# A change to a kernel

A Trainium2 kernel in raw Bass. Each change is traced through the code before it is run; then its result is given, and at the end why.

## The inputs

From the reference program:

~~~python
kernel_name = 'mk_conv_preact_d2_conv_nchw64_2e1203'
~~~

The reference program's inputs, by name, type and shape:

~~~text
x: float32 [8, 64, 256, 256]
L0_conv_weights1: float32 [64, 64, 32, 32]
L0_conv_weights2: float32 [64, 64, 32, 32]
L1_conv_Wq: float32 [64, 64]
L1_conv_bq: float32 [64]
L1_conv_Wk: float32 [64, 64]
L1_conv_bk: float32 [64]
L1_conv_Wv: float32 [64, 64]
L1_conv_bv: float32 [64]
L1_conv_Wo: float32 [8, 64]
L1_conv_bo: float32 [8]
~~~

## The kernel

This version passes the check below. Parts that the changes do not touch are left out, as marked.

~~~python
from contextlib import ExitStack
import concourse.bass as bass
import numpy as np
from concourse import mybir
F32 = mybir.dt.float32
I32 = mybir.dt.int32
U32 = mybir.dt.uint32
ALU = mybir.AluOpType
ACT = mybir.ActivationFunctionType
AX = mybir.AxisListType
P = 128
B, C, H, W = 8, 64, 256, 256
MODES = 32
KH = 2 * MODES
R = 4
GP = 512
J = GP // P
GROUPS = H * W // GP
GROUP_BITS = GROUPS.bit_length() - 1
NG = J * R
SEG = GROUPS // 4
TURN = 8
RX = 8
RR = 4
RP = 4
EPS = 1e-5
KV = 2 * C
QO = C + 2 * R
C_DR = 0
C_DC = C_DR + 2 * KH
C_DH = C_DC + 2 * MODES
C_DW = C_DH + 2 * P
C_ID = C_DW + W
C_GX = C_ID + P
C_GY = C_GX + NG
C_GM = C_GY + GROUPS + 1
C_END = C_GM + P
def shape_constants():
    t = np.zeros((P, C_END), np.float64)
    kh = np.concatenate([np.arange(MODES), np.arange(H - MODES, H)])
    kw = np.arange(MODES)
    p = np.arange(P)
    def weight(k, n):
        return np.where((k == 0) | (k == n - 1), 1.0, 2.0)
    def cosine(a, b, n):
        return np.cos(np.pi * ((a * b) % (2 * (n - 1))) / (n - 1))
    for j in range(2):
        h = 2 * p + j
        t[:, C_DR + j * KH:C_DR + (j + 1) * KH] = weight(h, H)[:, None] * cosine(h[:, None], kh[None, :], H)
        t[0:KH, C_DH + j * P:C_DH + (j + 1) * P] = weight(kh, H)[:, None] * cosine(kh[:, None], h[None, :], H)
        w = P * j + p
        t[:, C_DC + j * MODES:C_DC + (j + 1) * MODES] = weight(w, W)[:, None] * cosine(w[:, None], kw[None, :], W)
    t[0:MODES, C_DW:C_DW + W] = weight(kw, W)[:, None] * cosine(kw[:, None], np.arange(W)[None, :], W)
    t[KH:2 * KH, C_DH:C_DW] = t[0:KH, C_DH:C_DW]
    t[MODES:2 * MODES, C_DW:C_ID] = t[0:MODES, C_DW:C_ID]
    t[:, C_ID:C_ID + P] = np.eye(P)
    px = J * p[:, None] + np.arange(J)[None, :]
    t[:, C_GX:C_GX + NG] = np.repeat(px % W, R, axis=1)
    s = np.arange(GROUPS + 1) % GROUPS
    t[:, C_GY:C_GY + GROUPS + 1] = (GP // W) * s[None, :] + (J * p // W)[:, None]
    c = np.arange(C)
    same = (c[:, None] // 2 == c[None, :] // 2) / (2.0 * H * W)
    t[0:C, C_GM:C_GM + P] = np.concatenate([same, same], axis=1)
    return t.astype(np.float32)
def batches(eng, body):
    body(0, 0)
    with eng.Fori(0, (B - 2) // 2) as i:
        body(2 * i + 1, 1)
        body(2 * i + 2, 0)
    body(B - 1, 1)
def slots(eng, body, first=False, last=False, count=SEG):
    turns = count // TURN
    lo, hi = (1 if first else 0), (turns - 1 if last else turns)
    if first:
        for u in range(TURN):
            body(u, u)
    with eng.Fori(lo, hi) as t:
        for u in range(TURN):
            body(TURN * t + u, u)
    if last:
        for u in range(TURN):
            body(TURN * (turns - 1) + u, u)
def uses(s, u, ring):
    return (s - u) // TURN * (TURN // ring) + u // ring + 1
def is_end(s):
    return isinstance(s, int) and s == SEG
def reached(s, lag):
    return not isinstance(s, int) or s >= lag
def value(eng, v):
    return v if isinstance(v, int) else eng.to_reg(v)
def at_least(eng, sem, value):
    if isinstance(value, int) and value <= 0:
        return
    eng.wait_ge(sem, value)
def spectral_conv_and_sampled_attention(nc, x, w1, w2, Wq, bq, Wk, bk, Wv, bv, Wo, bo, consts, out):
    ctx = ExitStack()
    with ctx:
        def sb(name, shape, dt=F32):
            return ctx.enter_context(nc.sbuf_tensor(name, shape, dt))
        def sem(name):
            return ctx.enter_context(nc.semaphore(name))
        def sems(name, n):
            return [sem(f"{name}{i}") for i in range(n)]
        x1 = nc.dram_tensor("x1", (B * GROUPS, C, GP), F32, kind="Internal").ap()
        tab = [nc.dram_tensor(f"kv_rows{i}", (H * W, KV), F32, kind="Internal").ap() for i in range(2)]
# ... lines 106 to 114 left out
        ident = cst[:, C_ID:C_GX]
        gridx = cst[:, C_GX:C_GY]
        gridy = cst[:, C_GY:C_GM]
# ... lines 118 to 125 left out
        wqo = sb("wqo", [C + 1, 2, QO])
        xg = sb("xg", [C + 1, RX, GP])
        qs = sb("qs", [P, RR, J * C])
        idx = sb("idx", [P, RR, NG], U32)
        pos = sb("pos", [P, 2, NG])
        posi = sb("posi", [P, 2, NG], I32)
        posr = sb("posr", [P, 2, NG])
        above = sb("above", [P, 2, NG])
        rows = sb("rows", [P, RR, NG, KV])
        prod = sb("prod", [P, NG, C])
        pv = prod
        ysum = sb("ysum", [P, J, C])
        score = sb("score", [P, NG])
        xa = sb("xa", [P, RP, 2, GP])
        T1 = sb("T1", [P, 2, KH, C])
        T1s = sb("T1s", [P, 2, 2, C])
        wm = sb("wm", [P, 2, C, 2 * MODES])
        xds = sb("xds", [P, 2, MODES, 2])
        ofs = sb("ofs", [C, 2, MODES])
        V = sb("V", [MODES, C, 2, MODES])
        Vs = sb("Vs", [2 * MODES, 2, KH])
        x1o = sb("x1o", [P, 2, 2, GP])
        xd = sb("xd", [C + 1, 2, 4, GP])
        kvs = sb("kvs", [P, 2, 4, J * KV])
        Us = kvs[:, 0, 0:2, 0:W]
        bn = sb("bn", [P, C, 6])
        bnv = bn[:, :, :].rearrange("p c (e k) -> p c e k", e=2)
        msq = sb("msq", [P, C, 2])
        msqs = sb("msqs", [P, C])
        st = sb("st", [P, 2 * C])
# ... lines 156 to 162 left out
        meanc = norm[0:C, 0:C]
        def bank(name):
            return ctx.enter_context(nc.psum_tensor(name, [P, 512], F32))
        ps_qo = [bank("ps_qo0"), bank("ps_qo1")]
        ps_y = bank("ps_y")
        ps_m = bank("ps_m")
        ps_a = bank("ps_a")
        ps_b = [bank(f"ps_b{i}") for i in range(3)]
        PM_SUM, PM_GS, PM_MB, PM_W = 0, 4, 64, 128
        q = ps_a[:, 0:J * C]
        attn = ps_a[:, J * C:J * C + NG]
        consts_loaded = sem("consts_loaded")
        weights_loaded = sem("weights_loaded")
        memsets_done = sem("memsets_done")
        w_transposed = sem("w_transposed")
        w_copied = sem("w_copied")
        xg_loaded = sems("xg_loaded", RX)
        qo_ready = sem("qo_ready")
        q_copied = sem("q_copied")
        pos_step = sem("pos_step")
        idx_ready = sem("idx_ready")
        gathered = [sems(f"gathered{u}_", 2) for u in range(RR)]
        prod_done = sem("prod_done")
        score_ready = sem("score_ready")
        attn_ready = sem("attn_ready")
        q_staged = sem("q_staged")
        pv_done = sem("pv_done")
        y_summed = sem("y_summed")
        y_ready = sem("y_ready")
# ... lines 192 to 216 left out
        kv_stored = sems("kv_stored", 2)
# ... lines 218 to 222 left out
        norm_ready = sem("norm_ready")
        wn_ready = sem("wn_ready")
        wkvqo_ready = sem("wkvqo_ready")
        STAT_STEPS = 11
        def lead(eng):
            eng.wait_ge(consts_loaded, 16)
        block = ctx.enter_context(nc.Block())
        @block.sync
        def _(sp):
            sp.dma_start(cst[:, :], consts).then_inc(consts_loaded, 16)
            for i, (w, b) in enumerate(((Wk, bk), (Wv, bv), (Wq, bq))):
                sp.dma_start(wb[0:C, i, 0:C], w).then_inc(weights_loaded, 16)
                sp.dma_start(wb[0:C, i, C:C + 1], b.rearrange("(n o) -> n o", o=1)).then_inc(weights_loaded, 16)
            sp.dma_start(wob[:, 0:C], Wo).then_inc(weights_loaded, 16)
            sp.dma_start(wob[:, C:C + 1], bo.rearrange("(n o) -> n o", o=1)).then_inc(weights_loaded, 16)
            def load_planes(n, s, u, again):
                k = 2 * SEG * n + SEG * again + s
                used, read = value(sp, k - RP + 1), value(sp, SEG * n + (SEG if again else s - RP + 1))
                lead(sp)
                at_least(sp, xa_used, used)
                at_least(sp, rowdct_done, read)
                sp.dma_start(xa[:, u % RP, :, :], x_planes[bass.ds(C * n + 2 * s, 2), :, :].rearrange("i p f -> p i f")
                             ).then_inc(xa_loaded[u % RP], 16)
            def load_mixing(n, s, u):
                if u % 2 == 0:
                    at_least(sp, mixed, SEG * n + s - 2)
                    for half in range(2):
                        sp.dma_start(wm[C * half:C * (half + 1), u // 2 % 2, :, :],
                                     w_modes[half][:, :, bass.ds(MODES * s, 2 * MODES)]).then_inc(wm_loaded[u // 2 % 2], 16)
            def load_groups(n, s, u):
                at_least(sp, kv_ready, GROUPS * n + 4 * s - 4)
                sp.dma_start(xd[0:C, u % 2, :, :], x1[bass.ds(GROUPS * n + 4 * s, 4), :, :].rearrange("g c f -> c g f")
                             ).then_inc(xd_loaded[u % 2], 16)
            def x1_complete(n):
                for k in range(2):
                    sp.wait_ge(x1_stored[k], 16 * (SEG // 2) * (n + 1))
            def load_x1(G, u):
                at_least(sp, out_stored[u], 16 * (uses(G, u, RX) - 1))
                sp.dma_start(xg[0:C, u, :], x1[bass.ds(G, 1), :, :].rearrange("g c f -> c (g f)")
                             ).then_inc(xg_loaded[u], 16)
            def store_out(G, u):
                ready = value(sp, G + 1)
                lead(sp)
                sp.wait_ge(out_ready, ready)
                b, s = G >> GROUP_BITS, G & (GROUPS - 1)
                if not isinstance(G, int):
                    b = b.with_bounds(max_val=B - 1)
                sp.dma_start(out_v[bass.ds(b, 1), :, bass.ds(s, 1), :].rearrange("b c s f -> c (b s f)"),
                             xg[0:C, u, :]).then_inc(out_stored[u], 16)
            def store_and_load(G, u, load=True):
                if not isinstance(G, int) or G >= 4:
                    store_out(G - 4, (u - 4) % TURN)
                if load:
                    load_x1(G + 2, (u + 2) % TURN)
            slots(sp, lambda s, u: load_planes(0, s, u, 0), first=True)
            slots(sp, lambda s, u: load_mixing(0, s, u), first=True)
            slots(sp, lambda s, u: load_planes(0, s, u, 1), first=True)
            x1_complete(0)
            load_x1(0, 0)
            load_x1(1, 1)
            slots(sp, lambda s, u: load_groups(0, s, u), first=True)
            def batch(b, par):
                n = b + 1
                G0 = GROUPS * b
                if isinstance(b, int) and b == B - 1:
                    def slot(s, u):
                        store_and_load(G0 + s, u, load=not (isinstance(s, int) and s >= GROUPS - 2))
                    slots(sp, slot, last=True, count=GROUPS)
                    return
                def slot_a(s, u):
                    store_and_load(G0 + s, u)
                    load_planes(n, s, u, 0)
                def slot_b(s, u):
                    store_and_load(G0 + SEG + s, u)
                    load_mixing(n, s, u)
                def slot_c(s, u):
                    store_and_load(G0 + 2 * SEG + s, u)
                    load_planes(n, s, u, 1)
                def slot_d(s, u):
                    store_and_load(G0 + 3 * SEG + s, u)
                    if isinstance(s, int) and s == 0:
                        x1_complete(n)
                    load_groups(n, s, u)
                slots(sp, slot_a, first=isinstance(b, int) and b == 0)
                slots(sp, slot_b)
                slots(sp, slot_c)
                slots(sp, slot_d, first=True)
            batches(sp, batch)
            for G in range(B * GROUPS - 4, B * GROUPS):
                store_out(G, G % RX)
# ... lines 313 to 315 left out
        def _(pool):
            def gather(G, u, par):
                ready, used = value(pool, G + 1), value(pool, G - RR + 1)
                lead(pool)
                pool.wait_ge(idx_ready, ready)
                at_least(pool, pv_done, used)
                for k in range(NG):
                    nc.gpsimd.indirect_dma_start(
                        out=rows[:, u % RR, k, :], out_offset=None, in_=tab[par],
                        in_offset=bass.IndirectOffsetOnAxis(ap=idx[:, u % RR, k:k + 1], axis=0),
                    ).then_inc(gathered[u % RR][k * 2 // NG], 16)
            def batch(b, par):
                stored = value(pool, 16 * (SEG // 2) * (b + 1))
                lead(pool)
                for k in range(2):
                    pool.wait_ge(kv_stored[k], stored)
                slots(pool, lambda s, u: gather(GROUPS * b + s, u, par),
                      first=isinstance(b, int) and b == 0, count=GROUPS)
            batches(pool, batch)
        @block.tensor
        def _(pe):
            mm_ = nc.tensor.matmul
            pe.wait_ge(consts_loaded, 16)
            def rowdct(n, s, u):
                k = SEG * n + s
                at_least(pe, t1_written, k - 1)
                at_least(pe, kv_copied, GROUPS * n)
                pe.wait_ge(xa_loaded[u % RP], 16 * (2 * SEG // RP * n + uses(s, u, RP)))
                T = ps_b[u % 2][:, 0:4 * KH].rearrange("w (v i k) -> w v i k", v=2, i=2)
                for v in range(2):
                    for i in range(2):
                        for j in range(2):
                            a = j * W + v * P
                            last = mm_(T[:, v, i, :], xa[:, u % RP, i, a:a + P], Dr[:, j, :], start=(j == 0), stop=(j == 1))
                last.then_inc(rowdct_done, 1)
# ... lines 351 to 359 left out
            def mix(n, s, u):
# ... lines 361 to 364 left out
                pe.wait_ge(xds_ready, scaled)
                pe.wait_ge(wm_loaded[u // 2 % 2], loaded)
                at_least(pe, ofs_ready, kept)
                for kw in range(MODES):
# ... lines 369 to 371 left out
            def modes_to_partitions(n, s):
                kept, left = value(pe, SEG * n + s + 1), value(pe, SEG * n + s)
                lead(pe)
                pe.wait_ge(ofs_ready, kept)
                at_least(pe, v_written, left)
                for half in range(2):
                    last = nc.tensor.transpose(ps_b[2][0:MODES, C * half:C * (half + 1)], ofs[:, half, :], ident[0:C, 0:C])
                last.then_inc(of_transposed, 1)
            def stage_b(n, s, u):
# ... lines 381 to 386 left out
                if is_end(s):
                    modes_to_partitions(n, SEG - 1)
            def columns(n, s, u):
                k = SEG * n + s
                pe.wait_ge(v_staged, k + 1)
                at_least(pe, us_ready, k)
                mm_(ps_b[0][:, 0:W], Vs[:, :, :].rearrange("m i k -> m (i k)"), Dw, start=True, stop=True).then_inc(u_ready, 1)
            def planes(n, s, u):
                k = SEG * n + s
# ... lines 396 to 402 left out
            def stage_c(n, s, u):
                if not is_end(s):
                    columns(n, s, u)
                if reached(s, 1):
                    planes(n, s - 1, (u - 1) % TURN)
            def kv(n, s, u):
                pe.wait_ge(xd_loaded[u % 2], 16 * (SEG // 2 * n + uses(s, u, 2)))
                for i in range(4):
                    at_least(pe, kv_copied, GROUPS * n + 4 * s + i - 1)
                    px = xd[:, u % 2, i, :].rearrange("c (p j) -> c j p", j=J)
                    for j in range(J):
                        last = mm_(ps_b[i % 2][:, KV * j:KV * (j + 1)], px[:, j, :], wkv[:, :], start=True, stop=True)
                    last.then_inc(kv_ready, 1)
            def statistic(f):
                pe.wait_ge(stat_step, STAT_STEPS * f + 5)
                for q in range(2):
                    last = mm_(ps_m[0:C, PM_SUM + q:PM_SUM + q + 1], st[:, C * q:C * (q + 1)], ones[:, 0:1],
                               start=True, stop=True)
                last.then_inc(sums_ready, 1)
                pe.wait_ge(stat_step, STAT_STEPS * f + 6)
                mm_(ps_m[:, PM_GS:PM_GS + 2], gmean, cs[:, :], start=True, stop=True).then_inc(sums_ready, 1)
            def spread_mean(n):
                pe.wait_ge(mean_spread, 2 * n + 1)
                mm_(ps_m[:, PM_MB:PM_MB + C], ones[0:C, :], meanc, start=True, stop=True).then_inc(mean_spread, 1)
            def normalised_weights(n):
                pe.wait_ge(norm_ready, 2 * (n + 1))
                mm_(ps_m[0:C + 1, PM_W:PM_W + KV + QO], norm[:, :], waug[:, :], start=True, stop=True).then_inc(wn_ready, 1)
            def front(G, u, par):
                at_least(pe, q_copied, G - 1)
                pe.wait_ge(xg_loaded[u], 16 * uses(G, u, RX))
                px = xg[:, u, :].rearrange("c (p j) -> c j p", j=J)
                for j in range(J):
                    last = mm_(ps_qo[u % 2][:, QO * j:QO * (j + 1)], px[:, j, :], wqo[:, par, :], start=True, stop=True)
                last.then_inc(qo_ready, 1)
            def finish(G, u):
                summed, written = value(pe, G + 1), value(pe, G)
                lead(pe)
                pe.wait_ge(y_summed, summed)
                at_least(pe, out_ready, written)
                for j in range(J):
                    last = nc.tensor.transpose(ps_y[0:C, P * j:P * (j + 1)], ysum[:, j, :], ident)
                last.then_inc(y_ready, 1)
            slots(pe, lambda s, u: rowdct(0, s, u), first=True)
            pe.wait_ge(weights_loaded, 16 * 8)
            pe.wait_ge(memsets_done, 10)
            for i in range(3):
                nc.tensor.transpose(ps_m[0:C + 1, C * i:C * (i + 1)], wb[0:C, i, :], ident[0:C, 0:C])
            nc.tensor.transpose(ps_m[0:C + 1, 3 * C:3 * C + 2 * R], wob[:, :], ident[0:2 * R, 0:2 * R]
                                ).then_inc(w_transposed, 1)
            pe.wait_ge(w_copied, 2)
            mm_(ps_m[0:C + 1, 256:256 + 2 * R], wb[:, 2, :], woT[:, :], start=True, stop=True).then_inc(w_transposed, 1)
            pe.wait_ge(w_copied, 3)
            statistic(0)
# ... lines 456 to 464 left out
            slots(pe, lambda s, u: kv(0, s, u), first=True)
            def batch(b, par):
                n = b + 1
                G0 = GROUPS * b
                first = isinstance(b, int) and b == 0
                def main(G, u, wpar=par, has_next=True):
                    if has_next:
                        front(G + 1, (u + 1) % TURN, wpar)
                    if not isinstance(G, int) or G >= 2:
                        finish(G - 2, (u - 2) % TURN)
                if isinstance(b, int) and b == B - 1:
                    slots(pe, lambda s, u: main(G0 + s, u, has_next=not (isinstance(s, int) and s == GROUPS - 1)),
                          last=True, count=GROUPS)
                    return
                def slot_a(s, u):
                    main(G0 + s, u)
                    rowdct(n, s, u)
                def slot_b(s, u):
                    main(G0 + SEG + s, u)
                    stage_b(n, s, u)
                def slot_c(s, u):
                    main(G0 + 2 * SEG + s, u)
                    stage_c(n, s, u)
                def slot_d(s, u):
                    main(G0 + 3 * SEG + s, u, 1 - par if isinstance(s, int) and s == SEG - 1 else par)
                    kv(n, s, u)
                slots(pe, slot_a, first=first)
                statistic(2 * n)
                spread_mean(n)
                slots(pe, slot_b, first=True)
                stage_b(n, SEG, 0)
                slots(pe, slot_c, first=True)
                stage_c(n, SEG, 0)
                statistic(2 * n + 1)
                normalised_weights(n)
                ready = value(pe, 2 * (n + 1))
                lead(pe)
                pe.wait_ge(wkvqo_ready, ready)
                slots(pe, slot_d, last=True)
            batches(pe, batch)
            finish(B * GROUPS - 2, TURN - 2)
            finish(B * GROUPS - 1, TURN - 1)
        @block.vector
        def _(dve):
            v_ = nc.vector
            v_.memset(ones[:, :], 1.0).then_inc(memsets_done, 1)
            v_.memset(xg[C:C + 1, :, :], 1.0).then_inc(memsets_done, 1)
            v_.memset(xd[C:C + 1, :, :, :], 1.0).then_inc(memsets_done, 1)
            v_.memset(norm[C:C + 1, 0:C], 0.0).then_inc(memsets_done, 1)
            v_.memset(norm[C:C + 1, C:C + 1], 1.0).then_inc(memsets_done, 1)
            v_.memset(wb[C:C + 1, :, 0:C], 0.0).then_inc(memsets_done, 1)
            v_.memset(wb[C:C + 1, :, C:C + 1], 1.0).then_inc(memsets_done, 1)
            v_.memset(idx[:, :, :], 0).then_inc(memsets_done, 1)
            v_.memset(xds[:, :, :, :], 0.0).then_inc(memsets_done, 1)
            v_.memset(Vs[:, :, :], 0.0).then_inc(memsets_done, 1)
            dve.wait_ge(memsets_done, 10)
            dve.wait_ge(consts_loaded, 16)
            def plane_statistics(n, s, phase, planes):
                for i in range(2):
                    last = v_.bn_stats(bn[:, bass.ds(2 * s + i, 1), :].rearrange("p c k -> p (c k)"), planes[:, i, :])
                    last.then_inc(bn_done, 1)
                return last
            def rowdct_statistics(n, s, u):
                dve.wait_ge(xa_loaded[u % RP], 16 * (2 * SEG // RP * n + uses(s, u, RP)))
                plane_statistics(n, s, 0, xa[:, u % RP, :, :])
                dve.wait_ge(bn_done, 4 * SEG * n + 2 * s + 2)
                dve.sem_inc(xa_used, 1)
# ... lines 532 to 539 left out
            def add_planes(n, s, u):
                k = SEG * n + s
                dve.wait_ge(xa_loaded[u % RP], 16 * (2 * SEG // RP * n + SEG // RP + uses(s, u, RP)))
                at_least(dve, x1_stored[u % 2], 16 * (SEG // 2 * n + uses(s, u, 2) - 1))
                for i in range(2):
# ... lines 545 to 550 left out
            def stage_c(n, s, u):
                if reached(s, 1):
                    add_planes(n, s - 1, (u - 1) % TURN)
            def statistic(n, phase):
                f = STAT_STEPS * (2 * n + phase)
                dve.wait_ge(bn_done, 2 * SEG * (2 * n + phase + 1))
                v_.tensor_tensor(msq[:, :, :], bnv[:, :, :, 1], bnv[:, :, :, 1], op=ALU.mult).then_inc(stat_step, 1)
                v_.tensor_tensor(st[:, 0:C], bnv[:, :, 0, 1], bnv[:, :, 1, 1], op=ALU.add).then_inc(stat_step, 1)
                v_.tensor_tensor(st[:, C:2 * C], bnv[:, :, 0, 2], bnv[:, :, 1, 2], op=ALU.add).then_inc(stat_step, 1)
                dve.wait_ge(stat_step, f + 3)
                v_.tensor_tensor(msqs[:, :], msq[:, :, 0], msq[:, :, 1], op=ALU.add).then_inc(stat_step, 1)
                dve.wait_ge(stat_step, f + 4)
                v_.scalar_tensor_tensor(out=st[:, C:2 * C], in0=msqs[:, :], scalar=float(GP // 2), in1=st[:, C:2 * C],
                                        op0=ALU.mult, op1=ALU.add).then_inc(stat_step, 1)
                dve.wait_ge(sums_ready, 2 * (2 * n + phase) + 1)
                v_.tensor_scalar(cs[:, 0:1], ps_m[0:C, PM_SUM:PM_SUM + 1], float(GP // 2), None, op0=ALU.mult)\
# ... lines 567 to 572 left out
                dve.wait_ge(stat_step, f + 7)
                v_.tensor_tensor(mm[:, :], gs[:, 0:1], gs[:, 0:1], op=ALU.mult).then_inc(stat_step, 1)
                dve.wait_ge(stat_step, f + 8)
                v_.tensor_tensor(var[:, :], gs[:, 1:2], mm[:, :], op=ALU.subtract).then_inc(stat_step, 1)
                dve.wait_ge(stat_step, f + 9)
                v_.tensor_scalar(vare[:, :], var[:, :], 0.0, EPS, op0=ALU.max, op1=ALU.add).then_inc(stat_step, 1)
                dve.wait_ge(std_ready, 2 * n + phase + 1)
                v_.reciprocal(rstd[:, :], std[:, :]).then_inc(stat_step, 1)
                dve.wait_ge(stat_step, f + 11)
            def subtract_mean(n):
                v_.tensor_scalar(meanc, gmean[:, 0:C], cs[:, 0:1], None, op0=ALU.mult).then_inc(mean_spread, 1)
                dve.wait_ge(mean_spread, 2 * n + 2)
                dve.wait_ge(t1_written, SEG * (n + 1))
                for v in range(2):
                    v_.scalar_tensor_tensor(out=T1[:, v, 0, :], in0=ps_m[:, PM_MB:PM_MB + C], scalar=-2.0 * (H - 1),
                                            in1=T1[:, v, 0, :], op0=ALU.mult, op1=ALU.add).then_inc(t1_adjusted, 1)
            def normalisation(n):
                v_.tensor_scalar(norm[0:C, 0:C], ident[0:C, 0:C], rstd[0:C, 0:1], None, op0=ALU.mult)\
                    .then_inc(norm_ready, 1)
                v_.scalar_tensor_tensor(out=norm[0:C, C:C + 1], in0=gs[0:C, 0:1], scalar=-1.0, in1=rstd[0:C, :],
                                        op0=ALU.mult, op1=ALU.mult).then_inc(norm_ready, 1)
            def front(G, s, u):
                off = ps_qo[u % 2][:, 0:QO * J].rearrange("p (j q) -> p j q", j=J)[:, :, C:QO]\
                    .rearrange("p j (r a) -> p j r a", a=2)
                px = pos[:, 0, :].rearrange("p (j r) -> p j r", j=J)
                py = pos[:, 1, :].rearrange("p (j r) -> p j r", j=J)
                dve.wait_ge(qo_ready, G + 1)
                v_.tensor_tensor(px, off[:, :, :, 0], gridx.rearrange("p (j r) -> p j r", j=J), op=ALU.add)\
                    .then_inc(pos_step, 1)
                v_.tensor_scalar(py, off[:, :, :, 1], gridy[:, bass.ds(s, 1)], None, op0=ALU.add).then_inc(pos_step, 1)
                dve.wait_ge(pos_step, 7 * G + 2)
                v_.tensor_scalar(pos[:, :, :], pos[:, :, :], 0.0, float(W - 1), op0=ALU.max, op1=ALU.min)\
                    .then_inc(pos_step, 1)
                dve.wait_ge(pos_step, 7 * G + 3)
                v_.tensor_copy(posi[:, :, :], pos[:, :, :]).then_inc(pos_step, 1)
                dve.wait_ge(pos_step, 7 * G + 4)
                v_.tensor_copy(posr[:, :, :], posi[:, :, :]).then_inc(pos_step, 1)
                dve.wait_ge(pos_step, 7 * G + 5)
                v_.tensor_tensor(above[:, :, :], posr[:, :, :], pos[:, :, :], op=ALU.is_gt).then_inc(pos_step, 1)
                dve.wait_ge(pos_step, 7 * G + 6)
                v_.tensor_tensor(posr[:, :, :], posr[:, :, :], above[:, :, :], op=ALU.subtract).then_inc(pos_step, 1)
                dve.wait_ge(pos_step, 7 * G + 7)
                v_.scalar_tensor_tensor(out=idx[:, u % RR, :], in0=posr[:, 1, :], scalar=float(W), in1=posr[:, 0, :],
                                        op0=ALU.mult, op1=ALU.add).then_inc(idx_ready, 1)
            def attend(G, u):
                v = u % RR
                for k in range(2):
                    dve.wait_ge(gathered[v][k], 16 * (NG // 2) * uses(G, u, RR))
                dve.wait_ge(q_staged, G + 1)
                q_px = q.rearrange("p (j c) -> p j c", j=J).unsqueeze(2).broadcast_to([P, J, R, C])
                v_.tensor_tensor(prod[:, :, :].rearrange("p (j r) c -> p j r c", j=J),
                                 rows[:, v, :, 0:C].rearrange("p (j r) c -> p j r c", j=J), q_px, op=ALU.mult)\
                    .then_inc(prod_done, 1)
                dve.wait_ge(prod_done, G + 1)
                v_.tensor_reduce(score[:, :], prod[:, :, :], axis=AX.X, op=ALU.add).then_inc(score_ready, 1)
                dve.wait_ge(attn_ready, G + 1)
                v_.tensor_tensor(pv[:, :, :], rows[:, v, :, C:KV],
                                 attn.unsqueeze(2).broadcast_to([P, NG, C]), op=ALU.mult).then_inc(pv_done, 1)
                dve.wait_ge(pv_done, G + 1)
                v_.tensor_reduce(ysum[:, :, :], pv[:, :, :].rearrange("p (j r) c -> p j c r", j=J), axis=AX.X, op=ALU.add)\
                    .then_inc(y_summed, 1)
            def finish(G, u):
                dve.wait_ge(y_ready, G + 1)
                x1_px = xg[0:C, u, :].rearrange("c (p j) -> c j p", j=J)
                v_.tensor_tensor(x1_px, ps_y[0:C, :].rearrange("c (j p) -> c j p", j=J), x1_px, op=ALU.add)\
                    .then_inc(out_ready, 1)
# ... lines 639 to 647 left out
            def batch(b, par):
                n = b + 1
                G0 = GROUPS * b
                first = isinstance(b, int) and b == 0
                def main(s, u, prepare=None, has_next=True):
                    G = G0 + s
                    if has_next:
                        front(G + 1, s + 1, (u + 1) % TURN)
                    if prepare:
                        prepare()
                    if not isinstance(G, int) or G >= 2:
                        finish(G - 2, (u - 2) % TURN)
                    if not isinstance(G, int) or G >= 1:
                        attend(G - 1, (u - 1) % TURN)
                if isinstance(b, int) and b == B - 1:
                    slots(dve, lambda s, u: main(s, u, None, not (isinstance(s, int) and s == GROUPS - 1)),
                          last=True, count=GROUPS)
                    return
                def slot_a(s, u):
                    main(s, u, lambda: rowdct_statistics(n, s, u))
                def slot_b(s, u):
                    main(SEG + s, u, lambda: scale_spectrum(n, s, u))
                def slot_c(s, u):
                    main(2 * SEG + s, u, lambda: stage_c(n, s, u))
                slots(dve, slot_a, first=first)
                statistic(n, 0)
                subtract_mean(n)
                slots(dve, slot_b)
                slots(dve, slot_c, first=True)
                stage_c(n, SEG, 0)
                statistic(n, 1)
                normalisation(n)
                slots(dve, lambda s, u: main(3 * SEG + s, u))
# ... lines 681 to 685 left out
        def _(act):
            def copy(o, i):
                return nc.scalar.activation(o, i, ACT.Copy)
            def keep_rowdct(n, s, u):
                act.wait_ge(rowdct_done, SEG * n + s + 1)
                for i in range(2):
                    last = copy(T1[:, :, :, bass.ds(2 * s + i, 1)].rearrange("w v k c -> w v (k c)"),
                                ps_b[u % 2][:, 0:4 * KH].rearrange("w (v i k) -> w v i k", v=2, i=2)[:, :, i, :])
                last.then_inc(t1_written, 1)
            def stage_rows(n, s):
                k = SEG * n + s
                at_least(act, coldct_done, k)
                for half in range(2):
                    last = copy(T1s[:, :, half, :], T1[:, :, bass.ds(MODES * half + s, 1), :].rearrange("w v k c -> w v (k c)"))
                last.then_inc(t1_staged, 1)
            def keep_mixed(n, s):
                k = SEG * n + s
                act.wait_ge(mixed, k + 1)
                at_least(act, of_transposed, k)
                copy(ofs[:, :, :], ps_b[1][0:C, 0:2 * MODES].rearrange("o (m h) -> o h m", h=2)).then_inc(ofs_ready, 1)
            def keep_modes(n, s):
                act.wait_ge(of_transposed, SEG * n + s + 1)
                copy(V[:, :, :, bass.ds(s, 1)].rearrange("m o h k -> m h (o k)"),
                     ps_b[2][0:MODES, 0:P].rearrange("m (h o) -> m h o", h=2)).then_inc(v_written, 1)
            def stage_b(n, s, u):
                if not is_end(s):
# ... lines 712 to 714 left out
                if reached(s, 1):
                    keep_mixed(n, s - 1)
                if is_end(s):
                    keep_modes(n, SEG - 1)
            def stage_channels(n, s, u):
                k = SEG * n + s
                act.wait_ge(memsets_done, 10)
                at_least(act, u_ready, k)
                for i in range(2):
                    last = copy(Vs[MODES * i:MODES * (i + 1), i, :],
                                V[:, bass.ds(2 * s + i, 1), :, :].rearrange("m o h k -> m (o h k)"))
                last.then_inc(v_staged, 1)
            def keep_columns(n, s, u):
                k = SEG * n + s
                act.wait_ge(u_ready, k + 1)
                at_least(act, plane_ready, 2 * (k - 1))
                copy(Us[:, u % 2, :], ps_b[0][:, 0:W]).then_inc(us_ready, 1)
            def store_x1(n, s, u):
                k = SEG * n + s
                act.wait_ge(x1_written, 2 * k + 2)
                act.dma_start(x1[bass.ds(GROUPS * n, GROUPS), bass.ds(2 * s, 2), :], x1o[:, u % 2, :, :])\
                    .then_inc(x1_stored[u % 2], 16)
# ... lines 737 to 745 left out
            def before_c(n):
                act.wait_ge(v_written, SEG * (n + 1))
                for k in range(2):
                    at_least(act, kv_stored[k], 16 * (SEG // 2) * n)
            def keep_kv(n, s, u, par):
                at_least(act, kv_stored[u % 2], 16 * (SEG // 2 * n + uses(s, u, 2) - 1))
                for i in range(4):
                    act.wait_ge(kv_ready, GROUPS * n + 4 * s + i + 1)
                    copy(kvs[:, u % 2, i, :], ps_b[i % 2][:, :]).then_inc(kv_copied, 1)
                act.wait_ge(kv_copied, GROUPS * n + 4 * s + 4)
                act.dma_start(tab_v[par][bass.ds(4 * s, 4), :, :].rearrange("g p f -> p g f"), kvs[:, u % 2, :, :])\
                    .then_inc(kv_stored[u % 2], 16)
            def deviation(n, phase):
                act.wait_ge(stat_step, STAT_STEPS * (2 * n + phase) + 10)
                nc.scalar.activation(std[:, :], vare[:, :], ACT.Sqrt).then_inc(std_ready, 1)
            def keep_weights(n, par):
                act.wait_ge(wn_ready, n + 1)
                copy(wkv[:, :], ps_m[0:C + 1, PM_W:PM_W + KV]).then_inc(wkvqo_ready, 1)
                copy(wqo[:, par, :], ps_m[0:C + 1, PM_W + KV:PM_W + KV + QO]).then_inc(wkvqo_ready, 1)
            def front(G, u):
                act.wait_ge(qo_ready, G + 1)
                act.wait_ge(pos_step, 7 * G + 2)
                at_least(act, q_staged, G - RR + 1)
                copy(qs[:, u % RR, :].rearrange("p (j c) -> p j c", j=J),
                     ps_qo[u % 2][:, 0:QO * J].rearrange("p (j q) -> p j q", j=J)[:, :, 0:C]).then_inc(q_copied, 1)
            def attend(G, u):
                act.wait_ge(q_copied, G + 1)
                at_least(act, pv_done, G)
                copy(q, qs[:, u % RR, :]).then_inc(q_staged, 1)
                act.wait_ge(score_ready, G + 1)
                nc.scalar.activation(attn, score[:, :], ACT.Sigmoid, scale=float(C) ** -0.5)\
                    .then_inc(attn_ready, 1)
            slots(act, lambda s, u: keep_rowdct(0, s, u), first=True)
            act.wait_ge(w_transposed, 1)
            copy(waug[:, 0:3 * C], ps_m[0:C + 1, 0:3 * C]).then_inc(w_copied, 1)
            copy(woT[:, :], ps_m[0:C + 1, 3 * C:3 * C + 2 * R]).then_inc(w_copied, 1)
            act.wait_ge(w_transposed, 2)
            copy(waug[:, 3 * C:3 * C + 2 * R], ps_m[0:C + 1, 256:256 + 2 * R]).then_inc(w_copied, 1)
            deviation(0, 0)
            act.wait_ge(t1_adjusted, 2)
# ... lines 786 to 794 left out
            def batch(b, par):
                n = b + 1
                G0 = GROUPS * b
                first = isinstance(b, int) and b == 0
                def main(G, u, prepare=None, has_next=True):
                    if has_next:
                        front(G + 1, (u + 1) % TURN)
                    if prepare:
                        prepare()
                    if not isinstance(G, int) or G >= 1:
                        attend(G - 1, (u - 1) % TURN)
                if isinstance(b, int) and b == B - 1:
                    slots(act, lambda s, u: main(G0 + s, u, None, not (isinstance(s, int) and s == GROUPS - 1)),
                          last=True, count=GROUPS)
                    return
                def slot_a(s, u):
                    main(G0 + s, u, lambda: keep_rowdct(n, s, u))
                def slot_b(s, u):
                    main(G0 + SEG + s, u, lambda: stage_b(n, s, u))
                def slot_c(s, u):
                    main(G0 + 2 * SEG + s, u, lambda: stage_c(n, s, u))
                def slot_d(s, u):
                    main(G0 + 3 * SEG + s, u, lambda: keep_kv(n, s, u, 1 - par))
                slots(act, slot_a, first=first)
                deviation(n, 0)
                act.wait_ge(t1_adjusted, 2 * (n + 1))
                slots(act, slot_b, first=True)
                stage_b(n, SEG, 0)
                before_c(n)
                slots(act, slot_c, first=True)
                stage_c(n, SEG, 0)
                deviation(n, 1)
                keep_weights(n, 1 - par)
                slots(act, slot_d)
            batches(act, batch)
            attend(B * GROUPS - 1, TURN - 1)
_INS = ["x", "L0_conv_weights1", "L0_conv_weights2", "L1_conv_Wq", "L1_conv_bq", "L1_conv_Wk", "L1_conv_bk",
        "L1_conv_Wv", "L1_conv_bv", "L1_conv_Wo", "L1_conv_bo"]
def kernel(**inputs):
# ... lines 834 to 840 left out
    for name, a in named:
        arrays[f"in_{name}"] = a
        args.append(nc.dram_tensor(f"in_{name}", a.shape, _mybir.dt.from_np(a.dtype), kind="ExternalInput").ap())
    args.append(nc.dram_tensor("out_x", (B, C, H, W), _mybir.dt.float32, kind="ExternalOutput").ap())
# ... lines 845 to 848 left out
~~~

## The check

Each version is built for the chip and then run in the instruction-level simulator with its race detector on. The run must end, and the outputs must be finite and agree with the reference within bounds. A version can fail by a data race, a semaphore race, a deadlock, NaN or inf, wrong values, a read of memory that it has not written, or a refusal by the build. The simulator fills memory that was never written with NaN and refuses most reads of bytes that still belong to an earlier tile. The race detector takes semaphore waits and drains, with what follows from them, as order. Queue order serves between TensorE's matmuls and transposes, except in the row-tile case below; on another engine it does not order a compute instruction's write after an earlier compute instruction's read, whatever the distance. It also counts as data races, when nothing orders them, two engines on one PSUM bank and 32-partition quadrant, reads included; two matmuls from different row tiles of one tiling mode into one bank and quadrant; and two Pool instructions in which different Q7 cores both read or both write the same 16 partitions, the cores being counted from each operand's start partition. A wait on an engine's compute instruction covers its earlier compute instructions. Most reads of SBUF or PSUM bytes last written under another tensor's name are refused, padding included.

## Change 1, to the kernel above

~~~diff
--- before.py
+++ after.py
@@ -26,6 +26,10 @@
 EPS = 1e-5
 KV = 2 * C
 QO = C + 2 * R
+LAST = TURN - 1
+HELPED = NG - 2
+EARLY = J - 1
+SPREAD = TURN - 1
 C_DR = 0
 C_DC = C_DR + 2 * KH
 C_DH = C_DC + 2 * MODES
@@ -33,7 +37,7 @@
 C_ID = C_DW + W
 C_GX = C_ID + P
 C_GY = C_GX + NG
-C_GM = C_GY + GROUPS + 1
+C_GM = C_GY + GROUPS + TURN
 C_END = C_GM + P
 def shape_constants():
     t = np.zeros((P, C_END), np.float64)
@@ -56,8 +60,8 @@
     t[:, C_ID:C_ID + P] = np.eye(P)
     px = J * p[:, None] + np.arange(J)[None, :]
     t[:, C_GX:C_GX + NG] = np.repeat(px % W, R, axis=1)
-    s = np.arange(GROUPS + 1) % GROUPS
-    t[:, C_GY:C_GY + GROUPS + 1] = (GP // W) * s[None, :] + (J * p // W)[:, None]
+    s = np.arange(GROUPS + TURN) % GROUPS
+    t[:, C_GY:C_GY + GROUPS + TURN] = (GP // W) * s[None, :] + (J * p // W)[:, None]
     c = np.arange(C)
     same = (c[:, None] // 2 == c[None, :] // 2) / (2.0 * H * W)
     t[0:C, C_GM:C_GM + P] = np.concatenate([same, same], axis=1)
@@ -82,6 +86,14 @@
             body(TURN * (turns - 1) + u, u)
 def uses(s, u, ring):
     return (s - u) // TURN * (TURN // ring) + u // ring + 1
+def buffer_of(u):
+    return RR if u == LAST else u % RR
+def buffer_uses(G, u):
+    v = buffer_of(u)
+    turns = (G - u) // TURN
+    return 2 * turns + u // RR + 1 if v < RR - 1 else turns + 1
+def cut(i):
+    return P * i // SPREAD
 def is_end(s):
     return isinstance(s, int) and s == SEG
 def reached(s, lag):
@@ -131,7 +143,14 @@
         posi = sb("posi", [P, 2, NG], I32)
         posr = sb("posr", [P, 2, NG])
         above = sb("above", [P, 2, NG])
-        rows = sb("rows", [P, RR, NG, KV])
+        rows = sb("rows", [P, RR + 1, NG, KV])
+        xe = sb("xe", [C + 1, GP])
+        pose = sb("pose", [P, 2, 2])
+        posei = sb("posei", [P, 2, 2], I32)
+        poser = sb("poser", [P, 2, 2])
+        abovee = sb("abovee", [P, 2, 2])
+        idxe = sb("idxe", [P, 2])
+        idxt = sb("idxt", [2, P], I32)
         prod = sb("prod", [P, NG, C])
         pv = prod
         ysum = sb("ysum", [P, J, C])
@@ -142,10 +161,10 @@
         wm = sb("wm", [P, 2, C, 2 * MODES])
         xds = sb("xds", [P, 2, MODES, 2])
         ofs = sb("ofs", [C, 2, MODES])
-        V = sb("V", [MODES, C, 2, MODES])
         Vs = sb("Vs", [2 * MODES, 2, KH])
         x1o = sb("x1o", [P, 2, 2, GP])
         xd = sb("xd", [C + 1, 2, 4, GP])
+        V = xd[0:MODES, :, :, :].rearrange("m a g f -> m (a g f)").rearrange("m (o h k) -> m o h k", o=C, h=2)
         kvs = sb("kvs", [P, 2, 4, J * KV])
         Us = kvs[:, 0, 0:2, 0:W]
         bn = sb("bn", [P, C, 6])
@@ -166,6 +185,8 @@
         ps_qo = [bank("ps_qo0"), bank("ps_qo1")]
         ps_y = bank("ps_y")
         ps_m = bank("ps_m")
+        off_early = ps_qo[0][:, J * QO:J * QO + 2 * R]
+        idx_early = ps_qo[1][0:2, J * QO:J * QO + P]
         ps_a = bank("ps_a")
         ps_b = [bank(f"ps_b{i}") for i in range(3)]
         PM_SUM, PM_GS, PM_MB, PM_W = 0, 4, 64, 128
@@ -181,7 +202,13 @@
         q_copied = sem("q_copied")
         pos_step = sem("pos_step")
         idx_ready = sem("idx_ready")
-        gathered = [sems(f"gathered{u}_", 2) for u in range(RR)]
+        gathered = [sems(f"gathered{u}_", 2) for u in range(RR + 1)]
+        xe_loaded = sem("xe_loaded")
+        early_step = sem("early_step")
+        idxe_ready = sem("idxe_ready")
+        idxt_ready = sem("idxt_ready")
+        rows_from_sp = sem("rows_from_sp")
+        rows_from_act = sem("rows_from_act")
         prod_done = sem("prod_done")
         score_ready = sem("score_ready")
         attn_ready = sem("attn_ready")
@@ -226,6 +253,24 @@
         STAT_STEPS = 11
         def lead(eng):
             eng.wait_ge(consts_loaded, 16)
+        def table_complete(eng, b):
+            stored = value(eng, 16 * (SEG // 2) * (b + 1))
+            lead(eng)
+            for k in range(2):
+                eng.wait_ge(kv_stored[k], stored)
+        def take_rows(eng, engine, which, landed, G, u, par):
+            if u == 0:
+                return
+            ready, used = value(eng, (G - u) // TURN + 1), value(eng, G - u)
+            lead(eng)
+            eng.wait_ge(idxt_ready, ready)
+            at_least(eng, pv_done, used)
+            _, picked = nc.values_load_multi_w_load_instructions(
+                idxt[which:which + 1, cut(u - 1):cut(u)], engines=[engine], min_val=0, max_val=H * W - 1,
+                skip_runtime_bounds_check_because="the positions are clamped to the image")
+            for k, pixel in enumerate(picked):
+                p = cut(u - 1) + k
+                eng.dma_start(rows[p:p + 1, RR, HELPED + which, :], tab[par][bass.ds(pixel, 1), :]).then_inc(landed, 16)
         block = ctx.enter_context(nc.Block())
         @block.sync
         def _(sp):
@@ -260,6 +305,12 @@
                 at_least(sp, out_stored[u], 16 * (uses(G, u, RX) - 1))
                 sp.dma_start(xg[0:C, u, :], x1[bass.ds(G, 1), :, :].rearrange("g c f -> c (g f)")
                              ).then_inc(xg_loaded[u], 16)
+            def load_early(G):
+                read = value(sp, G - TURN + 1)
+                lead(sp)
+                at_least(sp, qo_ready, read)
+                sp.dma_start(xe[0:C, :], x1[bass.ds(G + LAST, 1), :, :].rearrange("g c f -> c (g f)")
+                             ).then_inc(xe_loaded, 16)
             def store_out(G, u):
                 ready = value(sp, G + 1)
                 lead(sp)
@@ -274,35 +325,46 @@
                     store_out(G - 4, (u - 4) % TURN)
                 if load:
                     load_x1(G + 2, (u + 2) % TURN)
+                    if (u + 2) % TURN == 0:
+                        load_early(G + 2)
             slots(sp, lambda s, u: load_planes(0, s, u, 0), first=True)
             slots(sp, lambda s, u: load_mixing(0, s, u), first=True)
             slots(sp, lambda s, u: load_planes(0, s, u, 1), first=True)
             x1_complete(0)
             load_x1(0, 0)
+            load_early(0)
             load_x1(1, 1)
             slots(sp, lambda s, u: load_groups(0, s, u), first=True)
             def batch(b, par):
                 n = b + 1
                 G0 = GROUPS * b
+                table_complete(sp, b)
+                def help_gather(G, u):
+                    take_rows(sp, mybir.EngineType.SP, 0, rows_from_sp, G, u, par)
                 if isinstance(b, int) and b == B - 1:
                     def slot(s, u):
                         store_and_load(G0 + s, u, load=not (isinstance(s, int) and s >= GROUPS - 2))
+                        help_gather(G0 + s, u)
                     slots(sp, slot, last=True, count=GROUPS)
                     return
                 def slot_a(s, u):
                     store_and_load(G0 + s, u)
                     load_planes(n, s, u, 0)
+                    help_gather(G0 + s, u)
                 def slot_b(s, u):
                     store_and_load(G0 + SEG + s, u)
                     load_mixing(n, s, u)
+                    help_gather(G0 + SEG + s, u)
                 def slot_c(s, u):
                     store_and_load(G0 + 2 * SEG + s, u)
                     load_planes(n, s, u, 1)
+                    help_gather(G0 + 2 * SEG + s, u)
                 def slot_d(s, u):
                     store_and_load(G0 + 3 * SEG + s, u)
                     if isinstance(s, int) and s == 0:
                         x1_complete(n)
                     load_groups(n, s, u)
+                    help_gather(G0 + 3 * SEG + s, u)
                 slots(sp, slot_a, first=isinstance(b, int) and b == 0)
                 slots(sp, slot_b)
                 slots(sp, slot_c)
@@ -319,16 +381,14 @@
                 lead(pool)
                 pool.wait_ge(idx_ready, ready)
                 at_least(pool, pv_done, used)
-                for k in range(NG):
+                v = buffer_of(u)
+                for k in range(HELPED if u == LAST else NG):
                     nc.gpsimd.indirect_dma_start(
-                        out=rows[:, u % RR, k, :], out_offset=None, in_=tab[par],
+                        out=rows[:, v, k, :], out_offset=None, in_=tab[par],
                         in_offset=bass.IndirectOffsetOnAxis(ap=idx[:, u % RR, k:k + 1], axis=0),
-                    ).then_inc(gathered[u % RR][k * 2 // NG], 16)
+                    ).then_inc(gathered[v][k * 2 // NG], 16)
             def batch(b, par):
-                stored = value(pool, 16 * (SEG // 2) * (b + 1))
-                lead(pool)
-                for k in range(2):
-                    pool.wait_ge(kv_stored[k], stored)
+                table_complete(pool, b)
                 slots(pool, lambda s, u: gather(GROUPS * b + s, u, par),
                       first=isinstance(b, int) and b == 0, count=GROUPS)
             batches(pool, batch)
@@ -433,6 +493,17 @@
                 px = xg[:, u, :].rearrange("c (p j) -> c j p", j=J)
                 for j in range(J):
                     last = mm_(ps_qo[u % 2][:, QO * j:QO * (j + 1)], px[:, j, :], wqo[:, par, :], start=True, stop=True)
+                if u == 0:
+                    loaded = value(pe, 2 * G + 16)
+                    lead(pe)
+                    pe.wait_ge(xe_loaded, loaded)
+                    last = mm_(off_early, xe[:, :].rearrange("c (p j) -> c j p", j=J)[:, EARLY, :], wqo[:, par, C:QO],
+                               start=True, stop=True)
+                if u == 1:
+                    ready = value(pe, (G - 1) // TURN + 1)
+                    lead(pe)
+                    pe.wait_ge(idxe_ready, ready)
+                    last = nc.tensor.transpose(idx_early, idxe[:, :], ident)
                 last.then_inc(qo_ready, 1)
             def finish(G, u):
                 summed, written = value(pe, G + 1), value(pe, G)
@@ -444,7 +515,7 @@
                 last.then_inc(y_ready, 1)
             slots(pe, lambda s, u: rowdct(0, s, u), first=True)
             pe.wait_ge(weights_loaded, 16 * 8)
-            pe.wait_ge(memsets_done, 10)
+            pe.wait_ge(memsets_done, 11)
             for i in range(3):
                 nc.tensor.transpose(ps_m[0:C + 1, C * i:C * (i + 1)], wb[0:C, i, :], ident[0:C, 0:C])
             nc.tensor.transpose(ps_m[0:C + 1, 3 * C:3 * C + 2 * R], wob[:, :], ident[0:2 * R, 0:2 * R]
@@ -510,6 +581,7 @@
             v_.memset(ones[:, :], 1.0).then_inc(memsets_done, 1)
             v_.memset(xg[C:C + 1, :, :], 1.0).then_inc(memsets_done, 1)
             v_.memset(xd[C:C + 1, :, :, :], 1.0).then_inc(memsets_done, 1)
+            v_.memset(xe[C:C + 1, :], 1.0).then_inc(memsets_done, 1)
             v_.memset(norm[C:C + 1, 0:C], 0.0).then_inc(memsets_done, 1)
             v_.memset(norm[C:C + 1, C:C + 1], 1.0).then_inc(memsets_done, 1)
             v_.memset(wb[C:C + 1, :, 0:C], 0.0).then_inc(memsets_done, 1)
@@ -517,7 +589,7 @@
             v_.memset(idx[:, :, :], 0).then_inc(memsets_done, 1)
             v_.memset(xds[:, :, :, :], 0.0).then_inc(memsets_done, 1)
             v_.memset(Vs[:, :, :], 0.0).then_inc(memsets_done, 1)
-            dve.wait_ge(memsets_done, 10)
+            dve.wait_ge(memsets_done, 11)
             dve.wait_ge(consts_loaded, 16)
             def plane_statistics(n, s, phase, planes):
                 for i in range(2):
@@ -614,10 +686,36 @@
                 dve.wait_ge(pos_step, 7 * G + 7)
                 v_.scalar_tensor_tensor(out=idx[:, u % RR, :], in0=posr[:, 1, :], scalar=float(W), in1=posr[:, 0, :],
                                         op0=ALU.mult, op1=ALU.add).then_inc(idx_ready, 1)
+                if u == 0:
+                    early_front(G, s)
+            def early_front(G, s):
+                off = off_early.rearrange("p (r a) -> p r a", a=2)[:, R - 2:R, :]
+                done = 7 * (G // TURN)
+                v_.tensor_tensor(pose[:, 0, :], off[:, :, 0], gridx[:, HELPED:NG], op=ALU.add).then_inc(early_step, 1)
+                v_.tensor_scalar(pose[:, 1, :], off[:, :, 1], gridy[:, bass.ds(s + LAST, 1)], None, op0=ALU.add)\
+                    .then_inc(early_step, 1)
+                dve.wait_ge(early_step, done + 2)
+                v_.tensor_scalar(pose[:, :, :], pose[:, :, :], 0.0, float(W - 1), op0=ALU.max, op1=ALU.min)\
+                    .then_inc(early_step, 1)
+                dve.wait_ge(early_step, done + 3)
+                v_.tensor_copy(posei[:, :, :], pose[:, :, :]).then_inc(early_step, 1)
+                dve.wait_ge(early_step, done + 4)
+                v_.tensor_copy(poser[:, :, :], posei[:, :, :]).then_inc(early_step, 1)
+                dve.wait_ge(early_step, done + 5)
+                v_.tensor_tensor(abovee[:, :, :], poser[:, :, :], pose[:, :, :], op=ALU.is_gt).then_inc(early_step, 1)
+                dve.wait_ge(early_step, done + 6)
+                v_.tensor_tensor(poser[:, :, :], poser[:, :, :], abovee[:, :, :], op=ALU.subtract).then_inc(early_step, 1)
+                dve.wait_ge(early_step, done + 7)
+                v_.scalar_tensor_tensor(out=idxe[:, :], in0=poser[:, 1, :], scalar=float(W), in1=poser[:, 0, :],
+                                        op0=ALU.mult, op1=ALU.add).then_inc(idxe_ready, 1)
             def attend(G, u):
-                v = u % RR
+                v = buffer_of(u)
                 for k in range(2):
-                    dve.wait_ge(gathered[v][k], 16 * (NG // 2) * uses(G, u, RR))
+                    columns = (HELPED if u == LAST else NG) - NG // 2 if k else NG // 2
+                    dve.wait_ge(gathered[v][k], 16 * columns * buffer_uses(G, u))
+                if u == LAST:
+                    dve.wait_ge(rows_from_sp, 16 * P * ((G - LAST) // TURN + 1))
+                    dve.wait_ge(rows_from_act, 16 * P * ((G - LAST) // TURN + 1))
                 dve.wait_ge(q_staged, G + 1)
                 q_px = q.rearrange("p (j c) -> p j c", j=J).unsqueeze(2).broadcast_to([P, J, R, C])
                 v_.tensor_tensor(prod[:, :, :].rearrange("p (j r) c -> p j r c", j=J),
@@ -718,7 +816,7 @@
                     keep_modes(n, SEG - 1)
             def stage_channels(n, s, u):
                 k = SEG * n + s
-                act.wait_ge(memsets_done, 10)
+                act.wait_ge(memsets_done, 11)
                 at_least(act, u_ready, k)
                 for i in range(2):
                     last = copy(Vs[MODES * i:MODES * (i + 1), i, :],
@@ -765,6 +863,12 @@
             def front(G, u):
                 act.wait_ge(qo_ready, G + 1)
                 act.wait_ge(pos_step, 7 * G + 2)
+                if u == 0:
+                    act.wait_ge(early_step, 7 * (G // TURN) + 2)
+                if u == 1:
+                    at_least(act, rows_from_sp, 16 * P * ((G - 1) // TURN))
+                    at_least(act, rows_from_act, 16 * P * ((G - 1) // TURN))
+                    copy(idxt[:, :], idx_early).then_inc(idxt_ready, 1)
                 at_least(act, q_staged, G - RR + 1)
                 copy(qs[:, u % RR, :].rearrange("p (j c) -> p j c", j=J),
                      ps_qo[u % 2][:, 0:QO * J].rearrange("p (j q) -> p j q", j=J)[:, :, 0:C]).then_inc(q_copied, 1)
@@ -803,6 +907,8 @@
                         prepare()
                     if not isinstance(G, int) or G >= 1:
                         attend(G - 1, (u - 1) % TURN)
+                    take_rows(act, mybir.EngineType.Activation, 1, rows_from_act, G, u, par)
+                table_complete(act, b)
                 if isinstance(b, int) and b == B - 1:
                     slots(act, lambda s, u: main(G0 + s, u, None, not (isinstance(s, int) and s == GROUPS - 1)),
                           last=True, count=GROUPS)
~~~

### Trace

1. Hunks, in order.
- Constants: LAST=7, HELPED=14, EARLY=3, SPREAD=7. `C_GM` moves so gridy holds 136 columns.
- Helpers `buffer_of`, `buffer_uses`, `cut`.
- `rows` gets a fifth buffer. New: `xe`, `pose`, `posei`, `poser`, `abovee`, `idxe`, `idxt`.
- `V` becomes a view of `xd[0:32]`.
- `off_early` (ps_qo[0], columns 288 to 295) and `idx_early` (ps_qo[1], partitions 0 to 1, columns 288 to 415).
- Eight added semaphores, two of them in `gathered`.
- `table_complete` and `take_rows`. SP: `load_early`, `help_gather`. Pool: 14 columns at u=7.
- PE front: an extra matmul at u=0, a transpose at u=1. Memset count 11.
- DVE: `early_front`, and new waits in `attend`. ACT: `idxt` copy, `take_rows`, `table_complete`.

2. Sizes. GROUPS=128, SEG=32. `rows` grows by 16*128*4 = 8192 bytes and `xe` by 2048; the rest is under 1 KiB. Removing `V` frees 16384 bytes, so usage falls.
The view: xd has 2*4*512 = 4096 floats per partition, and V needs 64*2*32 = 4096.
The ones row of xd is partition 64, outside V's 0 to 31. Reads stay under the name `xd`.

3. Does V clash with xd? ACT writes V in `keep_modes` after `of_transposed`. PE increments that in stage b, behind every earlier `kv`, and those matmuls waited for `xd_loaded`. Loads and reads of the previous xd are therefore finished.
The other way, SP's `load_groups(n, 0, 0)` follows `x1_complete(n)`, in slot_d at integer s=0, or before the first load for n=0. A full `x1_stored` needs the last `x1_written`. The bodies of `planes` and `add_planes` are partly left out, but the last store is of planes made from `us_ready`, then `u_ready`, then `v_staged`, which ACT raises after reading V. The reads precede the loads.

4. Buffers and counts. Buffers by u: 0,1,2,3,0,1,2,4. Buffers 0 to 2 are used twice a turn, buffers 3 and 4 once. u=4 in turn 0 gives `buffer_uses` 2, u=0 in turn 1 gives 3, u=3 in turn 1 gives 2, u=7 in turn 0 gives 1.
At u=7 Pool issues k=0..13: 8 on semaphore 0 and 6 on semaphore 1. `columns` is 8, then 14-8 = 6. These agree.
Pool waits `pv_done >= G-3`, which covers the old use at G-4 or G-8.

5. `xe`. `load_early(G)` waits `qo_ready >= G-7`, which is the front of G-8, the earlier reader. PE waits 2*G+16: 16 at G=0, 32 at G=8, 2048 at G=1016, matching 16 per turn. Row 64 is filled by the new memset, and PE waits for 11 memsets (count: 11).
At the batch end, SP slot 126 loads group G0+128+7 after `x1_complete(n)`. In the final batch slots 126 and 127 skip loads, as no front follows. The call for `front(0, ...)` is in left-out lines.

6. Early positions. k=14,15 means j=3 and r=2,3. `EARLY` selects j=3, `off[:, R-2:R, :]` selects r, and `gridx[:, 14:16]` agrees. The largest s is 128 at the next batch, so column 135 is read, the last of 136, holding s=7. Weights use the same `par` as the owning batch.
`early_step` is raised seven times a turn; the waits are done+2 to done+7. The final write of `idxe` raises `idxe_ready`.
Can the next turn overwrite live data? PE's transpose of `idxe` precedes `qo_ready` 8t+2, which DVE awaits in the next front, so `idxe` and `poser` are free. `pose`, `posei` and `abovee` were covered by the done+5 to done+7 waits.

7. PSUM. In ps_qo[0], ACT at u=0 waits `pos_step` and `early_step` done+2, after both DVE reads of `off_early`. In ps_qo[1], ACT reads `idx_early` only after `pos_step` 7G+2, so DVE has finished with that bank.
PE reuses either bank on `q_copied`, raised by the later ACT copy, which covers the earlier one. The columns end at 416 of 512. The PSUM page's `has_written` clearing affects no open accumulation, since every matmul there is a lone group. Operands: `idxe` [128,2] with ident [128,128] gives [2,128] in fp32, legal for PE.

8. `idxt`. ACT copies integers at most 65535 to I32, exact. Before the copy at 8t+1 it waits both `rows_from` counts at 2048*t, so every DMA issued after the old register reads has landed. SP and ACT read after `idxt_ready >= t+1`. At t=0 the waits are zero and skipped.
Cuts are 0,18,36,54,73,91,109,128, so all 128 partitions are served. Each `rows` destination is one partition through dim 0.

9. Could more than one set of increments meet the `rows_from` waits? The Trainium skill's DMA engine page says two DMAs in flight on one semaphore make a partial count meaningless. Here DVE waits for the complete 2048*(t+1), and the next turn needs `pv_done >= 8t+8`, raised after that wait. The count is the total of everything issued, so it is unambiguous.
WAR on buffer 4: `used = G-u = 8t` covers attend(8t-1).

10. Table. Both queues run `table_complete`. The old table is overwritten one batch later in slot_d, after DVE consumed its last rows and ACT waited for the `rows_from` totals.

11. Deadlock at u=1? SP at slot 8t+1 has already issued its loads and blocks on `idxt_ready` t+1 and `pv_done` 8t. ACT front(8t+1) runs in its main(8t); PE's transpose needs DVE's front(8t), which needs `xe` from SP slot 8t-2. attend(8t-1) runs in DVE main(8t) and needs rows issued by slot 8t-1. Nothing waits on SP beyond slot 8t+1.
ACT's `take_rows` stands after attend(G-1), so its own staging is already issued. At a batch boundary SP waits for kv stores whose xd loads SP has issued and whose ACT stores depend on nothing later from SP. The printed lines give no cycle.

12. Magnitudes. `rows_from_*` reaches 16*128*128 = 262144, while the previous largest count is `gathered` at 16*8*256 = 32768. Is there a ceiling? The Trainium skill does not say, nor how many registers the 19 picked values may take. These stay open as risks, not findings.

13. Weighing. No printed line yields a race, wrong column or cycle. The riskiest new access is the single-row HWDGE fill of buffer 4 beside the `idxt` reuse; it is closed by `at_least(eng, pv_done, used)` and the two `rows_from` waits ahead of the `idxt` copy. The forecast is a pass, with residual doubt over the large semaphore counts and the register loads.

Verdict before the run: it passes the check (chance of passing: 66 in 100).

### Result

The version passed the check. It also gave the right result on a Trainium2 chip.

## Why change 1 passed

A near version read memory that it had not written, or went out of bounds:

~~~text
RuntimeError: Attempt to read data for sbuf tensor xe (id: 23) accessed memory that's partially uninitialized
~~~

From that version to this one:

~~~diff
--- before.py
+++ after.py
@@ -516,5 +516,5 @@
             slots(pe, lambda s, u: rowdct(0, s, u), first=True)
             pe.wait_ge(weights_loaded, 16 * 8)
-            pe.wait_ge(memsets_done, 10)
+            pe.wait_ge(memsets_done, 11)
             for i in range(3):
                 nc.tensor.transpose(ps_m[0:C + 1, C * i:C * (i + 1)], wb[0:C, i, :], ident[0:C, 0:C])
@@ -582,4 +582,5 @@
             v_.memset(xg[C:C + 1, :, :], 1.0).then_inc(memsets_done, 1)
             v_.memset(xd[C:C + 1, :, :, :], 1.0).then_inc(memsets_done, 1)
+            v_.memset(xe[C:C + 1, :], 1.0).then_inc(memsets_done, 1)
             v_.memset(norm[C:C + 1, 0:C], 0.0).then_inc(memsets_done, 1)
             v_.memset(norm[C:C + 1, C:C + 1], 1.0).then_inc(memsets_done, 1)
@@ -589,5 +590,5 @@
             v_.memset(xds[:, :, :, :], 0.0).then_inc(memsets_done, 1)
             v_.memset(Vs[:, :, :], 0.0).then_inc(memsets_done, 1)
-            dve.wait_ge(memsets_done, 10)
+            dve.wait_ge(memsets_done, 11)
             dve.wait_ge(consts_loaded, 16)
             def plane_statistics(n, s, phase, planes):
@@ -816,5 +817,5 @@
             def stage_channels(n, s, u):
                 k = SEG * n + s
-                act.wait_ge(memsets_done, 10)
+                act.wait_ge(memsets_done, 11)
                 at_least(act, u_ready, k)
                 for i in range(2):
@@ -863,4 +864,6 @@
                 act.wait_ge(qo_ready, G + 1)
                 act.wait_ge(pos_step, 7 * G + 2)
+                if u == 0:
+                    act.wait_ge(early_step, 7 * (G // TURN) + 2)
                 if u == 1:
                     at_least(act, rows_from_sp, 16 * P * ((G - 1) // TURN))
~~~

The easiest place to break is row 64 of the new buffer. `xe` has `C + 1` = 65 partitions, and `load_early` fills only `xe[0:C, :]`. The matmul into `off_early` takes `xe[:, :]`, so all 65 rows are read; row 64 is the ones row that goes with the bias row of `wqo`.

Its only writer is `v_.memset(xe[C:C + 1, :], 1.0)`. On PE, `pe.wait_ge(memsets_done, 11)` covers it: the printed memsets number 11, and this wait stands ahead of the main loop's `front` calls.

The near version lacks that memset and waits for 10. Its message, a read of `xe` that is "partially uninitialized", names the buffer but not the instruction; the reader is likely the `off_early` matmul, the only printed read of `xe`. The message and the check supply the rule: memory must be written before it is read.

The same diff adds `act.wait_ge(early_step, 7 * (G // TURN) + 2)`. Without it, ACT's copy from `ps_qo[0]` could meet DVE's reads of `off_early` in one bank and quadrant, which the check counts as a race. It also lets `q_copied` vouch to PE for those DVE reads. The near version stopped on `xe`, so that race alone was not run.

The trace in hindsight. Step 5 decided it: DMA into 64 rows, the memset for row 64, and 11 increments against a wait for 11. Step 7 closed the second difference, the `early_step` wait on bank `ps_qo[0]`. Step 13 ranked the fill of `rows` buffer 4 as riskiest; the near run points to `xe` instead, which the trace had already closed.

Step 12's doubts are settled for this kernel by the simulator and chip results: counts up to 16*128*128 = 262144 and up to 19 picked values per slot worked. Step 3 rested partly on the left-out bodies of `planes` and `add_planes`, and step 5 left the call for `front(0)` to unprinted lines.

To carry over. When a new operand buffer carries a constant bias row that its DMA does not fill, check that something writes that row and that the reader's wait count includes the write. When another engine begins to read a PSUM bank, check that the bank's other reader waits for it.
